# A change to a kernel

A Trainium2 kernel in raw Bass. Each change is traced through the code before it is run; then its result is given, and at the end why.

## The inputs

From the reference program:

~~~python
kernel_name = 'mk_conv_preact_d4_conv_nchw32_r2_b2d618'
~~~

The reference program's inputs, by name, type and shape:

~~~text
x: float32 [4, 32, 256, 256]
L0_conv_weight: float32 [32, 32, 3, 3]
L0_conv_bias: float32 [32]
L1_conv_weights1: float32 [32, 32, 32, 32]
L1_conv_weights2: float32 [32, 32, 32, 32]
L2_conv_conv_w: float32 [32, 32]
L2_conv_conv_b: float32 [32]
L3_conv_conv_w: float32 [1152, 201]
L3_conv_bn_gamma: float32 [1152]
L3_conv_bn_beta: float32 [1152]
L3_conv_bn_mean: float32 [1152]
L3_conv_bn_var: float32 [1152]
~~~

## The kernel

This version passes the check below. Parts that the changes do not touch are left out, as marked.

~~~python
import itertools
from contextlib import ExitStack
import concourse.bass as bass
from concourse import mybir
ALU = mybir.AluOpType
ACT = mybir.ActivationFunctionType
AX = mybir.AxisListType
F32 = mybir.dt.float32
BF16 = mybir.dt.bfloat16
F32R = mybir.dt.float32r
ds = bass.ds
B, C, H, W = 4, 32, 256, 256
P = 128
HO, WO = H // 2, W // 2
PW = WO + 2
IMG_N = (HO + 2) * PW
MODES = 32
RT = 4
NT = HO // RT
TILE = RT * WO
NPOOL = 5
KW = 52
TAPS3 = 9
FEAT = C * 3
EPS = 1e-5
NCH, CR = 8, 16
CN = CR * WO
L1PE = NT + 8 + 2
NPAIR = NT // 2
RP = 2 * RT
NBLK = HO // RP
UN = RT * PW
OUTS = [16 * (NT // 4 - (k > 1)) for k in range(4)]
ARENA = 26432
LINKS = 89
ADDS = 8 + 7
NADDS = ADDS * NPAIR
NTWO = 3 * NPAIR
WR_DONE = (1, 0, 4, 6, 2, 3, 5, 7)
WR_DVE = (1, 4, 6)
FR = RT + 1
FN = FR * PW
NSH = 6
MXR = 3 * 3 * 3 * WO
MXI = MXR // 3
NW5 = 15
MAXV = 127.0
MAGIC = 12582912.0
MAX_ROWS = [(i, jj) for i in range(3) for jj in range(3)]
CST = {}
_n = 0
for _name, _w in (("ident", 128), ("group", 128), ("dftw", 2 * 64), ("dfth", 4 * 128), ("phase", 128),
                  ("idfth", 256), ("idftw", 128), ("dcmask", 128), ("edges", 9 * 25), ("twice", 2 * 128)):
    CST[_name] = (_n, _n + _w)
    _n += _w
CST_N = _n
def shifts(radius, m, n):
    found = [(d, 2 * d + m - n + radius) for d in (-1, 0, 1)]
    found = [(d, k) for d, k in found if 0 <= k <= 2 * radius]
    return found[0][0], found[0][1], len(found)
def pool_adds(k, n):
    return n if k == 0 else 8 + n - (n >= 3)
def pool_windows(parity):
    return [(i * H // NPOOL - parity + 1) // 2 for i in range(NPOOL)]
def build(nc, x, w0, b0, w2, w2t, b2, mixw, w3a, w3b, bn, cst, out):
    with ExitStack() as ctx:
        def sb(name, n, dt=F32):
            return ctx.enter_context(nc.sbuf_tensor(name, [P, n], dt))
        def sem(name):
            return ctx.enter_context(nc.semaphore(name))
# ... lines 71 to 73 left out
        img = sb("img", IMG_N)
# ... lines 75 to 78 left out
        w2c = sb("w2c", P)
        w5 = [sb(f"w5_{n}", 9 * P, F32R) for n in range(4)]
        bnst = sb("bnst", NT * 6)
        small = sb("small", 288)
        psum = ctx.enter_context(nc.psum_tensor("psum", [P, 8, 512], F32))
        SMALL_BANK = 6
        gn_dram = nc.dram_tensor("gn_dram", (P, IMG_N), F32, kind="Internal").ap()
        bn_dram = nc.dram_tensor("bn_dram", (2, 9 * P), F32, kind="Internal").ap()
        mx_dram = nc.dram_tensor("mx_dram", (HO + 1, MXR), F32, kind="Internal").ap()
        grid = img[:, :].rearrange("p (r w) -> p r w", w=PW)
        def rows(r, n, c=1, w=WO):
            return grid[:, ds(r, n), c:c + w]
        def tile4(ap):
            return ap.rearrange("p (r w) -> p r w", w=WO)
        def cs(name, p0=0, p1=P):
            return consts[p0:p1, CST[name][0]:CST[name][1]]
        def wk(off, n, p0=0, p1=P):
            return work[p0:p1, off:off + n]
        used = [0]
        def col(n=1):
            used[0] += n
            assert used[0] <= 288
            return small[:, used[0] - n:used[0]]
# ... lines 102 to 116 left out
        def wkr(off, n):
            return workr[:, off:off + n]
# ... lines 119 to 153 left out
        TERMS = ((3, (4, 5)), (1, (6, 7)), (0, (0, 2)), (2, (1, 3)))
        pairs = img[:, :].rearrange("p (t two w) -> p t two w", two=2, w=PW)
        def tap_parts(taps, radius, quads):
            ts = taps.rearrange("p (dy dx n o) -> p dy dx n o", dy=3, dx=3, n=4)
            for m2, m1, n2, n1 in itertools.product(range(2), repeat=4):
                if 2 * m2 + m1 in quads:
                    dy, ky, ny = shifts(radius, m1, n1)
                    dx, kx, nx = shifts(radius, m2, n2)
                    yield (ts[:, dy + 1:dy + 1 + ny, dx + 1:dx + 1 + nx, 2 * n2 + n1, :], slice(64 * m2 + 32 * m1, 64 * m2 + 32 * m1 + 32),
                           slice(ky, ky + 2 * ny - 1, 2), slice(kx, kx + 2 * nx - 1, 2))
        fsp = psum[:, 4:6, :].rearrange("p a n -> p (a n)")[:, 0:25 * C].rearrange("p (ky kx o) -> p ky kx o", ky=5, kx=5)
        def urow(t, i):
            return t[:, UN * i:UN * i + UN].rearrange("p (r w) -> p r w", w=PW)
        r_t = [wk(4 * 9 * PW * k, 4 * 9 * PW) for k in range(2)]
        a_t = [wk(9360 + 9 * PW * k, 9 * PW) for k in range(2)]
        b_t = [wk(11700 + 10 * PW * k, 10 * PW) for k in range(2)]
# ... lines 170 to 173 left out
        xs = [[xp[p][:, TILE * k:TILE * k + TILE] for k in range(2)] for p in range(2)]
        pd_t = [wk(19972 + 512 * k, 512) for k in range(6)]
        acc_t = [wk(23044 + 512 * k, 512) for k in range(4)]
        mz = wkr(4680, 2 * MXI)
        mxt = wk(4680 + 2 * MXI, 512)
        mzq = mz.rearrange("p (m1 jj v w) -> p v m1 jj w", m1=2, jj=3, v=3)
        mxq = psum[:, 0, :].rearrange("p (m2 m1 w) -> p m1 m2 w", m2=2, m1=2)
        fps = psum[:, 6:8, :].rearrange("p a n -> p (a n)")[:, 0:FN]
        s_const, s_fill = sem("s_const"), sem("s_fill")
        s_xa = [sem(f"s_xa{k}") for k in range(2)]
        s_minmax, s_sums = sem("s_minmax"), sem("s_sums")
        s_mom0, s_mom0ps, s_var0, s_root0 = sem("s_mom0"), sem("s_mom0ps"), sem("s_var0"), sem("s_root0")
        s_amax, s_amaxps, s_adiag, s_adps = sem("s_amax"), sem("s_amaxps"), sem("s_adiag"), sem("s_adps")
        s_bnc, s_bnvar, s_bnroot, s_bnsc, s_bnd, s_bnrow, s_w3 = (
            sem("s_bnc"), sem("s_bnvar"), sem("s_bnroot"), sem("s_bnsc"), sem("s_bnd"), sem("s_bnrow"), sem("s_w3"))
        s_mx0, s_tail, s_guard = sem("s_mx0"), sem("s_tail"), sem("s_guard")
# ... lines 190 to 197 left out
        s_prodv, s_prod, s_mix, s_dup, s_ost, s_gz = sem("s_prodv"), sem("s_prod"), sem("s_mix"), sem("s_dup"), sem("s_ost"), sem("s_gz")
        s_inv, s_inva, s_invd, s_y1, s_x2 = sem("s_inv"), sem("s_inva"), sem("s_invd"), sem("s_y1"), sem("s_x2")
        s_pg, s_filt, s_fdiag, s_fsp, s_fbc, s_taps = (sem("s_pg"), sem("s_filt"), sem("s_fdiag"), sem("s_fsp"),
                                                       sem("s_fbc"), sem("s_taps"))
        s_conv2, s_x3, s_edge = sem("s_conv2"), sem("s_x3"), sem("s_edge")
        s_gn3 = sem("s_gn3")
        s_gnd = [sem(f"s_gnd{e}") for e in range(NCH)]
        s_mxp, s_mxr, s_mxz, s_mxd = sem("s_mxp"), sem("s_mxr"), sem("s_mxz"), sem("s_mxd")
        s_u, s_uh, s_ul, s_third, s_mid, s_sum2, s_sum1, s_clear, s_ones = (
            sem("s_u"), sem("s_uh"), sem("s_ul"), sem("s_third"), sem("s_mid"), sem("s_sum2"), sem("s_sum1"), sem("s_clear"), sem("s_ones"))
        s_ab3 = [sem(f"s_planes{k}") for k in range(2)]
        s_b0, s_gh, s_gl, s_shh, s_shl = (sem("s_shifted"), sem("s_gh"), sem("s_gl"), sem("s_shh"), sem("s_shl"))
        s_inr = [sem(f"s_inr{k}") for k in range(2)]
        s_odd = [sem(f"s_odd{k}") for k in range(2)]
        s_w5, s_parts, s_mxl = sem("s_w5"), sem("s_parts"), sem("s_mxl")
        s_half, s_fmax, s_two = sem("s_half"), sem("s_fmax"), sem("s_two")
        s_y3, s_pd, s_acc = sem("s_y3"), sem("s_pd"), sem("s_acc")
        s_out = [sem(f"s_out{k}") for k in range(4)]
        s_held, s_res, s_ident = sem("s_held"), sem("s_res"), sem("s_ident")
        def hold(eng, s, value):
            eng.wait_ge(s, value)
            eng.sem_inc(s_held, 1)
        V, A, G, T = nc.vector, nc.scalar, nc.gpsimd, nc.tensor
        sbk = psum[:, SMALL_BANK, :]
        class Chain:
            def __init__(self, eng, s, base):
                self.eng, self.s, self.base, self.n = eng, s, base, 0
            def __call__(self, ins):
                self.n += 1
                ins.then_inc(self.s, 1)
                self.eng.wait_ge(self.s, self.base + self.n)
        def load_maxima(eng, t8, p):
            eng.dma_start(xp[p][64:91, :].bitcast(F32).rearrange("p (r w) -> p r w", w=WO),
                          mx_dram.rearrange("r (n w) -> n r w", w=WO)[:, ds(t8, RP), :]).then_inc(s_odd[p], 16)
        block = ctx.enter_context(nc.Block())
        @block.sync
        def _(sp):
# ... lines 235 to 246 left out
            sp.wait_ge(s_fill, 4)
            sp.dma_start(mx_dram[0:1, 0:MXI], img[0:1, 0:MXI]).then_inc(s_mx0, 16)
            sp.wait_ge(s_mx0, 16)
            for b in range(B):
# ... lines 251 to 260 left out
                    if k == 4:
                        hold(sp, s_l1pe, b * L1PE + (NT + 10))
                    sp.dma_start(wr[k], mixw[:, 1024 * k:1024 * k + 1024]).then_inc(s_w[k], 16)
                for n, k in enumerate(WR_DONE):
                    hold(sp, s_mix, b * 16 + (n + 1))
                    sp.dma_start(wr[k], mixw[:, 1024 * (8 + k):1024 * (9 + k)]).then_inc(s_w[k], 16)
                byq = gn_dram.rearrange("(q c) n -> c q n", q=4)
                def load_planes(u8, k):
                    n9 = ds(u8 * PW, 9 * PW)
                    sp.dma_start(a_t[k][0:32, :], gn_dram[0:32, n9]).then_inc(s_ab3[k], 16)
                    sp.dma_start(b_t[k][0:32, PW:10 * PW], gn_dram[32:64, n9]).then_inc(s_ab3[k], 16)
                    sp.dma_start(a_t[k][64:128, :], gn_dram[0:64, n9]).then_inc(s_ab3[k], 16)
                    sp.dma_start(a_t[k][32:64, :], gn_dram[64:96, n9]).then_inc(s_ab3[k], 16)
                    sp.dma_start(b_t[k][32:64, PW:10 * PW], gn_dram[96:128, n9]).then_inc(s_ab3[k], 16)
                    sp.dma_start(b_t[k][64:128, PW:10 * PW], gn_dram[64:128, n9]).then_inc(s_ab3[k], 16)
                def load_pixels(u8, k):
                    for n in range(4):
                        sp.dma_start(r_t[k][32 * n:32 * n + 32, :].rearrange("p (q n) -> p q n", q=4),
                                     byq[:, :, ds(u8 * PW, 9 * PW)]).then_inc(s_inr[k], 16)
                def store_rows(e):
                    hold(sp, s_gn3, b * NCH + (e + 1))
                    r0 = 0 if e == 0 else 1 + CR * e
                    r1 = HO + 2 if e == NCH - 1 else 1 + CR * (e + 1)
                    sp.dma_start(gn_dram[:, r0 * PW:r1 * PW], img[:, r0 * PW:r1 * PW]).then_inc(s_gnd[e], 16)
                def load_next(i):
                    p = i % 2
                    if i < NPAIR - 2:
                        if i % 2 == 0:
                            hold(sp, s_gnd[i // 2 + 1], b * 16 + 16)
                        hold(sp, s_fmax, b * NT + (2 * i + 2))
                        load_planes(RP * (i + 2), p)
                    hold(sp, s_pd, b * (9 * NT) + (18 * i + 18))
                    load_maxima(sp, RP * (i + 1), (p + 1) % 2)
                    load_pixels(RP * (i + 1), (p + 1) % 2)
                store_rows(0)
                hold(sp, s_gnd[0], b * 16 + 16)
                load_planes(0, 0)
                load_pixels(0, 0)
                load_planes(RP, 1)
                store_rows(1)
                store_rows(2)
                hold(sp, s_ones, b * 2 + 2)
                hold(sp, s_mxd, b * 32 + 32)
                load_maxima(sp, 0, 0)
                for i in range(NPAIR - 1):
                    load_next(i)
                    if i % 2 == 1 and i // 2 + 3 < NCH:
                        store_rows(i // 2 + 3)
            for k in range(4):
                sp.wait_ge(s_out[k], B * OUTS[k] + 1)
            sp.wait_ge(s_tail, 16 + B * 32)
        @block.tensor
        def _(pe):
            def bank(n):
                return psum[:, n, :]
            def image_row(r):
                return img[:, r * PW + 1:r * PW + 1 + WO]
            pe.sem_inc(s_t0, 4)
            pe.wait_ge(s_const, 16 * 8)
            pe.wait_ge(s_mom0, 1)
            T.matmul(sbk[:, 0:8], cs("group"), st8, start=True, stop=True).then_inc(s_mom0ps, 1)
            pe.wait_ge(s_amax, 1)
            T.transpose(sbk[0:2, 128:256], amax2, cs("ident")).then_inc(s_amaxps, 1)
            pe.wait_ge(s_adiag, 1)
            T.matmul(sbk[:, 256:258], ones_row[0:2, :], adiag[0:2, :], start=True, stop=True).then_inc(s_adps, 1)
            def group_stats(b, g):
                pe.wait_ge(s_gnin, b * 3 + (g + 1))
                T.matmul(sbk[:, 0:2], cs("group"), mv, start=True, stop=True).then_inc(s_gnps, 1)
            for b in range(B):
                with pe.Fori(0, NCH) as e:
                    for v in range(4):
                        if v == 0:
                            pe.wait_ge(s_q, b * (NCH + 1) + e + 1)
                        if v == 3:
                            pe.wait_ge(s_q, b * (NCH + 1) + e + 2)
                        pe.wait_ge(s_t0, b * NT + e * 4 + (v + 1))
                        for s in range(9):
                            mm = T.matmul(bank(v), taps0[:, P * s:P * s + P],
                                          qgrid[:, ds(e * CR + (v * RT + s // 3), RT), s % 3:s % 3 + WO],
                                          start=(s == 0), stop=(s == 8))
                        mm.then_inc(s_conv0, 1)
                group_stats(b, 0)
                pe.wait_ge(s_x1, b * NT + (NT + 2))
# ... lines 344 to 397 left out
                for g in range(NT):
                    if g >= 4:
                        pe.wait_ge(s_x2, b * NT + (g - 3))
                    for r in range(RT):
                        mm = T.matmul(bank(2 + g % 4)[:, P * r:P * r + P], gsp[:, RT * g + r, :], cs("idftw"),
                                      start=True, stop=True)
                    mm.then_inc(s_y1, 1)
                group_stats(b, 1)
                pe.wait_ge(s_pg, b + 1)
# ... lines 407 to 409 left out
                for at, n in ((0, 512), (512, 288)):
                    mm = T.matmul(bank(4 + at // 512)[:, 0:n], w2c[0:C, :], fdiag[0:C, at:at + n], start=True, stop=True)
                mm.then_inc(s_fsp, 1)
                with pe.Fori(0, NBLK // 2) as j:
                    for p in range(2):
                        for i, (slot, banks) in enumerate(TERMS):
# ... lines 416 to 423 left out
                            for dx in range(3):
                                for n, (wt, part) in enumerate(((taps2h, uh[p]), (taps2h, ul[p]), (taps2l, uh[p]))):
                                    at = P * (3 * slot + dx)
                                    mm = T.matmul(bank(banks[p]), wt[:, at:at + P], urow(part, i)[:, :, dx:dx + WO],
                                                  start=(dx + n == 0), stop=(dx + n == 4))
                            mm.then_inc(s_conv2, 1)
                group_stats(b, 2)
                for g in range(NT):
                    if g % 4 == 0:
                        pe.wait_ge(s_gn3, b * NCH + (g // 4 + 1))
                    if g >= 4:
                        pe.wait_ge(s_mxr, b * NT + (g - 3))
                    for r in range(RT):
                        mm = T.transpose(bank(2 + g % 4)[:, P * r:P * r + P], image_row(RT * g + r + 1), cs("ident"))
                    mm.then_inc(s_mxp, 1)
                pe.wait_ge(s_mxr, b * NT + NT)
                for q in range(4):
                    mm = T.transpose(bank(0)[:, P * q:P * q + P], mxt[:, P * q:P * q + P], cs("ident"))
                mm.then_inc(s_mxp, 1)
                def features(j, v):
                    p, k = divmod(v, 2)
                    hi, lo = (t[k].rearrange("p (r w) -> p r w", w=PW)[:, 1:FR, 1:WO + 1] for t in (gh, gl))
                    pe.wait_ge(s_gl, b * NT + j * 4 + (v + 1))
                    pe.wait_ge(s_shh, b * (4 * NT) + j * 16 + (4 * v + 4))
                    pe.wait_ge(s_shl, b * (2 * NT) + j * 8 + (2 * v + 2))
                    return ((0, hi, P), (0, lo, P), (1, hi, P), (2, ys[k], P), (3, xs[p][k], 93))
                def product(m, n, terms, parts):
                    for i in parts:
                        wt, ft, kr = terms[i]
                        mm = T.matmul(bank(m % 6), w5[wt][0:kr, P * n:P * n + P], ft[0:kr], start=(i == 0), stop=(i == 4))
                    return mm
                def tile(j, v):
                    terms = features(j, v)
                    if v % 2 == 0:
                        pe.wait_ge(s_odd[v // 2], b * (16 * NT // 4) + j * 16 + 16)
                    for n in range(9):
                        m = 9 * v + n
                        pe.wait_ge(s_pd, b * (9 * NT) + j * 36 + (m + 13))
                        product(m, n, terms, range(5)).then_inc(s_y3, 1)
                terms = features(0, 0)
                pe.wait_ge(s_pd, b * (9 * NT) + 18)
                for n in range(6):
                    product(n, n, terms, range(4))
                pe.wait_ge(s_odd[0], b * (16 * NT // 4) + 16)
                for n in range(6):
                    product(n, n, terms, (4,)).then_inc(s_y3, 1)
                for n in range(6, 9):
                    pe.wait_ge(s_pd, b * (9 * NT) + (n + 13))
                    product(n, n, terms, range(5)).then_inc(s_y3, 1)
# ... lines 473 to 478 left out
        def _(act):
# ... lines 480 to 485 left out
            for b in range(B):
                for i in range(4):
                    act.wait_ge(s_xa[i % 2], b * 32 + (16 * (i // 2) + 16))
                    act.wait_ge(s_ident, b * 4 + (i + 1))
                    A.activation(junk[0], xa[i % 2], ACT.Identity, accum_out=sm[:, ds(b * 4 + i, 1)]).then_inc(s_ident, 1)
                    act.wait_ge(s_sums, b * 4 + (i + 2))
                    A.activation(junk[1], xa[i % 2], ACT.Square, accum_out=sq[:, ds(b * 4 + i, 1)]).then_inc(s_sums, 1)
            act.wait_ge(s_var0, 1)
            A.activation(sd0, ve0, ACT.Sqrt).then_inc(s_root0, 1)
            def root(b, g):
                act.wait_ge(s_ve, b * 3 + (g + 1))
                A.activation(sd, ve, ACT.Sqrt).then_inc(s_sd, 1)
            for b in range(B):
                act.wait_ge(s_ab, b + 1)
                def to_grid(e):
                    act.wait_ge(s_x[e], b * 16 + 16)
                    if e >= 2:
                        act.wait_ge(s_q, b * (NCH + 1) + (e - 1))
                    A.activation(tile4(ybuf[e % 2]), rows(1 + CR * e, CR), ACT.Identity,
                                 bias=ab[:, 1:2], scale=ab[:, 0:1]).then_inc(s_y, 1)
# ... lines 506 to 533 left out
                def sums1(n, t0, tiles):
                    act.wait_ge(s_x2, b * NT + (t0 + tiles))
                    src = rows(RT * t0 + 1, RT * tiles)
                    dst = unused[:, 0:TILE * tiles].rearrange("p (r w) -> p r w", w=WO)
                    act.wait_ge(s_sum1, b * 18 + (2 * n + 1))
                    A.activation(dst, src, ACT.Identity, accum_out=sm2[:, n:n + 1]).then_inc(s_sum1, 1)
                    act.wait_ge(s_sum1, b * 18 + (2 * n + 2))
                    A.activation(dst, src, ACT.Square, accum_out=sq2[:, n:n + 1]).then_inc(s_sum1, 1)
# ... lines 542 to 546 left out
                def high2(j, p, free=True):
                    for h in range(2):
                        act.wait_ge(s_u, b * (4 * NBLK) + j * 8 + (4 * p + 2 * h + 2))
                        if free:
                            act.wait_ge(s_conv2, b * (4 * NBLK) + j * 8 + (4 * p + 2 * h - 6))
                        half = slice(2 * UN * h, 2 * UN * h + 2 * UN)
                        A.activation(uh[p][:, half], ut[p][:, half], ACT.Identity, scale=(0.5 if h == 0 else 1.0)
                                     ).then_inc(s_uh, 1)
                def copy_third(j, p):
                    blk = 2 * j + p
                    act.wait_ge(s_conv2, b * (4 * NBLK) + (4 * blk + 2))
                    act.wait_ge(s_mid, b * (2 * NBLK) + (2 * blk + 4))
                    A.copy(third, psum[:, 6 + p, :]).then_inc(s_third, 1)
                def sums(j, p):
                    blk = 2 * j + p
                    act.wait_ge(s_edge, b * NBLK + (blk + 1))
                    r8 = rows(8 * blk + 1, RP)
                    act.wait_ge(s_sum2, b * (2 * NBLK) + 2 * blk + 1)
                    A.activation(unused[:, 0:2 * TILE].rearrange("p (r w) -> p r w", w=WO), r8, ACT.Identity,
                                 accum_out=sm2[:, ds(blk, 1)]).then_inc(s_sum2, 1)
                    act.wait_ge(s_sum2, b * (2 * NBLK) + 2 * blk + 2)
                    A.activation(unused[:, 0:2 * TILE].rearrange("p (r w) -> p r w", w=WO), r8, ACT.Square,
                                 accum_out=sq2[:, ds(blk, 1)]).then_inc(s_sum2, 1)
                act.wait_ge(s_x2, b * NT + NT)
                high2(0, 0, free=False)
# ... lines 572 to 593 left out
                sums(jl, 1)
                root(b, 2)
                act.wait_ge(s_rstd, b + 1)
                for e in range(NCH):
                    A.activation(rows(1 + CR * e, CR), rows(1 + CR * e, CR), ACT.Identity, bias=nmr, scale=rstd
                                 ).then_inc(s_gn3, 1)
                act.wait_ge(s_mxp, b * (NT + 1) + (NT + 1))
                for v in (0, 2):
                    A.copy(mzq[:, v, :, 1:3, :], mxq).then_inc(s_mxz, 1)
                    A.copy(mzq[:, v, :, 0, 1:WO], mxq[:, :, 1, 0:WO - 1]).then_inc(s_mxz, 1)
                act.wait_ge(s_mxz, b * 4 + 4)
                act.wait_ge(s_mxl, b * 2 + 2)
                act.wait_ge(s_guard, b * 3 + 3)
                act.dma_start(mx_dram[0:HO, MXI:MXR], mz.bitcast(F32)).then_inc(s_mxd, 16)
                act.dma_start(mx_dram[1:HO + 1, 0:MXI], mz[:, MXI:2 * MXI].bitcast(F32)).then_inc(s_mxd, 16)
                def shifted(j, p, k):
                    act.wait_ge(s_ab3[p], b * (96 * (NPAIR // 2)) + j * 96 + 96)
                    act.wait_ge(s_gl, b * NT + j * 4 + (2 * p + k))
                    at = RT * k * PW
                    A.copy(fps[0:64, :], b_t[p][0:64, at:at + FN]).then_inc(s_b0, 1)
                    A.copy(fps[64:128, :], b_t[p][64:128, PW + at - 1:PW + at - 1 + FN]).then_inc(s_b0, 1)
                def high(j, p, k, free=True):
                    act.wait_ge(s_fmax, b * NT + j * 4 + (2 * p + k + 1))
                    if free:
                        act.wait_ge(s_y3, b * (9 * NT) + j * 36 + (18 * p + 9 * k - 9))
                    A.copy(gh[k], fps).then_inc(s_gh, 1)
                def sides(t):
                    g = t.bitcast(F32).rearrange("p (r w) -> p r w", w=PW)
                    return g[32:64, 1:FR, 0:WO], g[96:128, 0:RT, 1:WO + 1]
                def side_high(j, p, k):
                    act.wait_ge(s_gh, b * NT + j * 4 + (2 * p + k + 1))
                    left, up = sides(gh[k])
                    for dst in (xs[p][k], ys[k]):
                        A.copy(tile4(dst[0:32, :]), left).then_inc(s_shh, 1)
                        A.copy(tile4(dst[32:64, :]), up).then_inc(s_shh, 1)
                def side_low(j, p, k):
                    act.wait_ge(s_gl, b * NT + j * 4 + (2 * p + k + 1))
                    left, up = sides(gl[k])
                    A.copy(tile4(ys[k][64:96, :]), left).then_inc(s_shl, 1)
                    A.copy(tile4(ys[k][96:128, :]), up).then_inc(s_shl, 1)
                def restore(j, v):
                    act.wait_ge(s_out[v % 4], b * OUTS[v % 4] + j * 16 + (16 * (v // 4) + 1))
                    A.activation(tile4(acc_t[v % 4]), rows(j * (4 * RT) + (v * RT + 1), RT),
                                 ACT.Identity, bias=mom[:, 0:1], scale=std).then_inc(s_res, 1)
                def store(j, v):
                    act.wait_ge(s_acc, b * NADDS + j * (2 * ADDS) + (v // 2 * ADDS + pool_adds(v % 2, 8) + 8))
                    act.dma_start(out[b, :, ds(j * (4 * TILE) + v * TILE, TILE)], acc_t[v % 4]).then_inc(s_out[v % 4], 16)
                act.wait_ge(s_tail, b * 32 + 16)
                act.wait_ge(s_guard, b * 3 + 3)
                for k in range(2):
                    shifted(0, 0, k)
                    high(0, 0, k, free=False)
                    side_high(0, 0, k)
                    restore(0, k)
                    side_low(0, 0, k)
                def step(j, p, more=True):
                    jn, pn = (j, 1) if p == 0 else (j + 1, 0)
                    if more:
                        shifted(jn, pn, 0)
                        high(jn, pn, 0)
                        side_high(jn, pn, 0)
                    restore(j, 2 * p + 2)
                    if more:
                        side_low(jn, pn, 0)
                        shifted(jn, pn, 1)
                    store(j, 2 * p)
                    if more:
                        high(jn, pn, 1)
                        side_high(jn, pn, 1)
                    restore(j, 2 * p + 3)
                    if more:
                        side_low(jn, pn, 1)
                    store(j, 2 * p + 1)
# ... lines 667 to 671 left out
        def _(pool):
# ... lines 673 to 679 left out
            pool.dma_start(bn_dram.rearrange("r (p n) -> p r n", n=TAPS3), bnsc.rearrange("p (r n) -> p r n", n=TAPS3)
                           ).then_inc(s_bnd, 16)
            G.memset(img[:, :], 0.0).then_inc(s_fill, 1)
            pool.wait_ge(s_bnd, 16)
            pool.dma_start(scale_row, bn_dram[0:1, :].to_broadcast([P, 9 * P])).then_inc(s_bnrow, 16)
# ... lines 685 to 712 left out
                def transform(j, p):
                    e0, e1 = (pairs[:, ds(j * 8 + (4 * p + d), RT), 0, :] for d in range(2))
                    o0, o1 = (pairs[:, ds(j * 8 + (4 * p + d), RT), 1, :] for d in range(2))
                    for i, (x0, x1, op) in enumerate(((o0, e1, ALU.add), (e1, o0, ALU.subtract),
                                                      (e0, e1, ALU.subtract), (o1, o0, ALU.subtract))):
                        if i % 2 == 0:
                            hold(pool, s_ul, b * (2 * NBLK) + j * 4 + (2 * p + i // 2 + 1))
                        G.tensor_tensor(urow(ut[p], i), x0, x1, op).then_inc(s_u, 1)
# ... lines 721 to 748 left out
        def _(v):
# ... lines 750 to 756 left out
            def rsqrt(link, r, var, root, t):
                link(V.reciprocal(r, root))
                link(V.tensor_tensor(t, r, r, ALU.mult))
                link(V.tensor_tensor(t, t, var, ALU.mult))
                link(V.tensor_scalar(t, t, -0.5, 1.5, ALU.mult, ALU.add))
                link(V.tensor_tensor(r, r, t, ALU.mult))
# ... lines 763 to 782 left out
            def by_batch(ap):
                return ap.rearrange("p (b i) -> p b i", i=4)
# ... lines 785 to 804 left out
            V.tensor_scalar(adiag[0:2, :], cs("ident", 0, 2)[:, 0:2], tmp1[0:2, :], None, ALU.mult).then_inc(s_adiag, 1)
# ... lines 806 to 829 left out
            for b in range(B):
                link = Chain(v, s_link, b * LINKS)
                def norm_start(g):
                    if g == 0:
                        link(V.bn_aggr(mv, bnst[:, :]))
                        link(V.tensor_tensor(tmp1, mv[:, 0:1], mv[:, 0:1], ALU.mult))
                        V.tensor_tensor(mv[:, 1:2], mv[:, 1:2], tmp1, ALU.add).then_inc(s_gnin, 1)
                    else:
                        link(V.tensor_reduce(mv, small_sums[:, :, 0:(9 if g == 1 else 16)], AX.X, ALU.add))
                        V.tensor_scalar(mv, mv, 1.0 / (HO * WO), None, ALU.mult).then_inc(s_gnin, 1)
                def norm_var(g):
                    v.wait_ge(s_gnps, b * 3 + (g + 1))
                    link(V.tensor_copy(mom, sbk[:, 0:2]))
                    link(V.tensor_tensor(tmp1, mom[:, 0:1], mom[:, 0:1], ALU.mult))
                    link(V.tensor_tensor(ve, mom[:, 1:2], tmp1, ALU.subtract))
                    V.tensor_scalar(ve, ve, 0.0, EPS, ALU.max, ALU.add).then_inc(s_ve, 1)
                def norm_root(g):
                    v.wait_ge(s_sd, b * 3 + (g + 1))
                    rsqrt(link, rstd, ve, sd, tmp1)
                def group_norm(g):
                    norm_start(g)
                    norm_var(g)
                    norm_root(g)
# ... lines 853 to 856 left out
                def quantise(e):
                    v.wait_ge(s_y, b * NCH + (e + 1))
                    V.tensor_scalar(ybuf[e % 2], ybuf[e % 2], MAXV, -MAXV, ALU.min, ALU.max).then_inc(s_clip, 1)
                    v.wait_ge(s_clip, b * NCH + (e + 1))
                    V.tensor_scalar(qgrid[:, 1 + CR * e:1 + CR * (e + 1), 1:WO + 1], tile4(ybuf[e % 2]),
                                    MAGIC, MAGIC, ALU.add, ALU.subtract).then_inc(s_q, 1)
# ... lines 863 to 930 left out
                def add_wave(j, k):
                    r = rows(j * (8 * RT) + (k * RT + 1), RT)
                    v.wait_ge(s_y1, b * NT + (j * 8 + (k + 1)))
                    V.tensor_tensor(r, tile4(psum[:, 2 + k % 4, :]), r, ALU.add).then_inc(s_x2, 1)
                def pool_width(j, l):
                    v.wait_ge(s_x2, b * NT + (j * 8 + 8))
                    return V.tensor_reduce(win[:, ds(j * 32 + HO * l, 32)],
                                           grid[:, ds(j * 32 + 1, 32), 1 + even[l]:1 + odd[l] + KW // 2], AX.X, ALU.add)
# ... lines 939 to 956 left out
                def pool_height(q, kk, h0):
                    return V.tensor_reduce(p25[q, 5 * kk:5 * kk + 5], wins[q, :, h0:h0 + KW // 2], AX.X, ALU.add)
# ... lines 959 to 970 left out
                def low2(j, p, halves=(0, 1)):
                    for h in halves:
                        hi, lo, t = (x[p][:, 2 * UN * h:2 * UN * h + 2 * UN] for x in (uh, ul, ut))
                        v.wait_ge(s_uh, b * (2 * NBLK) + (4 * j + 2 * p + h + 1))
                        if h == 0:
                            V.scalar_tensor_tensor(out=lo, in0=t, scalar=0.5, in1=hi.bitcast(F32),
                                                   op0=ALU.mult, op1=ALU.subtract).then_inc(s_ul, 1)
                        else:
                            V.tensor_tensor(lo, t, hi.bitcast(F32), ALU.subtract).then_inc(s_ul, 1)
# ... lines 980 to 997 left out
                def split_taps(k):
                    link(V.tensor_copy(hi[k], raw[k]))
                    V.tensor_tensor(lo[k], raw[k], hi[k].bitcast(F32), ALU.subtract).then_inc(s_taps, 1)
# ... lines 1001 to 1052 left out
                V.tensor_scalar(nmr, nmr, -1.0, None, ALU.mult).then_inc(s_rstd, 1)
                for k in range(2):
                    V.memset(b_t[k][:, 0:PW], 0.0).then_inc(s_guard, 1)
                    V.memset(xp[k][64:96, :].bitcast(F32), 1.0).then_inc(s_ones, 1)
                V.memset(mzq.bitcast(F32)[:, :, :, 0, 0:1], 0.0).then_inc(s_guard, 1)
                mx_rq = mxt.rearrange("p (q r) -> p r q", q=4)
                with v.Fori(0, NT // 4) as j:
                    for k in range(4):
                        v.wait_ge(s_mxp, b * (NT + 1) + j * 4 + (k + 1))
                        V.tensor_reduce(mx_rq[:, ds(j * (4 * RT) + k * RT, RT), :],
                                        psum[:, 2 + k, :].rearrange("p (r q c) -> p r q c", r=RT, q=4), AX.X, ALU.max
                                        ).then_inc(s_mxr, 1)
                def front(j, p, k, step):
                    base = b * NT + j * 4 + 2 * p + k
                    at = RT * k * PW
                    if step == 0:
                        v.wait_ge(s_b0, b * (2 * NT) + j * 8 + (4 * p + 2 * k + 2))
                        V.tensor_tensor(fps, fps, b_t[p][:, PW + at:PW + at + FN], ALU.max).then_inc(s_half, 1)
                    if step == 1:
                        v.wait_ge(s_half, base + 1)
                        V.tensor_tensor(fps, fps, a_t[p][:, at:at + FN], ALU.max).then_inc(s_fmax, 1)
                    if step == 2:
                        v.wait_ge(s_gh, base + 1)
                        V.tensor_tensor(gl[k], fps, gh[k].bitcast(F32), ALU.subtract).then_inc(s_gl, 1)
                def pair(j, p, more=True, first=False):
                    rv = r_t[p].rearrange("p (q r w) -> p q r w", q=4, w=PW)
                    v.wait_ge(s_inr[p], b * (32 * NPAIR) + j * 64 + 64)
                    for m in range(18):
                        k, n = divmod(m, 9)
                        i, jj = divmod(n, 3)
                        q, y0, x0 = 2 * (jj != 1) + (i != 1), int(i > 0) + RT * k, int(jj > 0)
                        v.wait_ge(s_y3, b * (9 * NT) + j * 36 + (18 * p + m + 1))
                        k6, n6 = divmod(m - 6, 9)
                        if n6 == 0:
                            v.wait_ge(s_two, b * NTWO + j * 6 + (3 * p + k6 + 4))
                        elif m == 0:
                            v.wait_ge(s_two, b * NTWO + j * 6 + (3 * p + 3))
                        elif k6 < 0:
                            v.wait_ge(s_acc, b * NADDS + j * (2 * ADDS) + (p * ADDS - ADDS + pool_adds(1, n6) + 8))
                        else:
                            v.wait_ge(s_acc, b * NADDS + j * (2 * ADDS) + (p * ADDS + pool_adds(k6, n6) + 8))
                        V.scalar_tensor_tensor(
                            out=tile4(pd_t[m % 6]), in0=tile4(psum[:, m % 6, :]), scalar=0.0,
                            in1=rv[:, q, y0:y0 + RT, x0:x0 + WO], op0=ALU.max, op1=ALU.mult).then_inc(s_pd, 1)
                        if m == 14:
                            v.wait_ge(s_pd, b * (9 * NT) + j * 36 + (18 * p + 32))
                            V.tensor_tensor(pd_t[13 % 6], pd_t[12 % 6], pd_t[13 % 6], ALU.add).then_inc(s_two, 1)
                        if n == 2:
                            v.wait_ge(s_pd, b * (9 * NT) + j * 36 + (18 * p + 9 * k + 20))
                            two = pd_t[(9 * k + 1) % 6]
                            V.tensor_tensor(two, pd_t[(9 * k) % 6], two, ALU.add).then_inc(s_two, 1)
                        jn, pn = (j, 1) if p == 0 else (j + 1, 0)
                        if m == 1 and not first:
                            front(j, p, 1, 2)
                        if more and m in (4, 6, 9):
                            front(jn, pn, 0, (4, 6, 9).index(m))
                        if more and m in (13, 15):
                            front(jn, pn, 1, (13, 15).index(m))
                v.wait_ge(s_mxz, b * 4 + 4)
                V.tensor_tensor(mzq[:, 1, :, 1:3, :], mxq, mzq[:, 0, :, 1:3, :].bitcast(F32), ALU.subtract
                                ).then_inc(s_mxl, 1)
                V.tensor_tensor(mzq[:, 1, :, 0, 1:WO], mxq[:, :, 1, 0:WO - 1], mzq[:, 0, :, 0, 1:WO].bitcast(F32),
                                ALU.subtract).then_inc(s_mxl, 1)
                for k in range(2):
                    for step in range(3):
                        front(0, 0, k, step)
                pair(0, 0, first=True)
                pair(0, 1)
                with v.Fori(1, NPAIR // 2 - 1) as j:
                    pair(j, 0)
                    pair(j, 1)
                pair(NPAIR // 2 - 1, 0)
# ... lines 1125 to 1127 left out
def _tables():
    import numpy as np
    t = np.zeros((P, CST_N), np.float64)
    def put(name, a):
        t[0:a.shape[0], CST[name][0]:CST[name][1]] = a
# ... lines 1133 to 1144 left out
    m2 = np.arange(2)[:, None]
# ... lines 1146 to 1148 left out
    put("phase", np.concatenate([np.tile(even, (64, 1)), np.tile(odd, (64, 1))]))
# ... lines 1150 to 1152 left out
    put("idftw", np.tile(np.concatenate([np.cos(a), np.sin(a)]), (2, 1)))
# ... lines 1154 to 1178 left out
def kernel(x, L0_conv_weight, L0_conv_bias, L1_conv_weights1, L1_conv_weights2, L2_conv_conv_w, L2_conv_conv_b,
# ... lines 1180 to 1183 left out
    def tiled(a, n):
        return np.tile(np.asarray(a), n)
    xj = np.asarray(x).reshape(B, C, HO, 2, WO, 2).transpose(0, 5, 3, 1, 2, 4).reshape(B, P, HO * WO)
    w0 = np.tile(np.asarray(L0_conv_weight).transpose(1, 2, 3, 0).reshape(C, 9 * C), (4, 1))
    w2 = np.tile(np.asarray(L2_conv_conv_w).transpose(1, 0), (4, 4))
    w2t = np.tile(np.asarray(L2_conv_conv_w), (1, 4))
    b0 = np.tile(np.asarray(L0_conv_bias).reshape(C, 1), (4, 1))
    b2 = np.tile(np.asarray(L2_conv_conv_b).reshape(C, 1), (4, 1))
    mw = np.concatenate([np.asarray(L1_conv_weights1), np.asarray(L1_conv_weights2)], 2)
    mw = mw.reshape(C, 2, 16, 2 * MODES, MODES).transpose(1, 3, 2, 4, 0).reshape(P, 16 * C * MODES)
    def columns(a):
        return a.reshape(a.shape[0], C, TAPS3, 2, 2).transpose(0, 2, 4, 3, 1).reshape(a.shape[0], -1)
# ... lines 1196 to 1204 left out
    for name, a in ins.items():
        a = np.ascontiguousarray(a)
        arrays[f"in_{name}"] = a
        args.append(nc.dram_tensor(f"in_{name}", a.shape, mybir.dt.from_np(a.dtype), kind="ExternalInput").ap())
    args.append(nc.dram_tensor("out_x", (B, P, HO * WO), F32, kind="ExternalOutput").ap())
# ... lines 1210 to 1213 left out
~~~

## The check

Each version is built for the chip and then run in the instruction-level simulator with its race detector on. The run must end, and the outputs must be finite and agree with the reference within bounds. A version can fail by a data race, a semaphore race, a deadlock, NaN or inf, wrong values, a read of memory that it has not written, or a refusal by the build. The simulator fills memory that was never written with NaN and refuses most reads of bytes that still belong to an earlier tile.

## Change 1, to the kernel above

~~~diff
--- before.py
+++ after.py
@@ -44,6 +44,7 @@
 MXR = 3 * 3 * 3 * WO
 MXI = MXR // 3
 NW5 = 15
+FIRST = (20, 21, 24)
 MAXV = 127.0
 MAGIC = 12582912.0
 MAX_ROWS = [(i, jj) for i in range(3) for jj in range(3)]
@@ -82,7 +83,6 @@
         small = sb("small", 288)
         psum = ctx.enter_context(nc.psum_tensor("psum", [P, 8, 512], F32))
         SMALL_BANK = 6
-        gn_dram = nc.dram_tensor("gn_dram", (P, IMG_N), F32, kind="Internal").ap()
         bn_dram = nc.dram_tensor("bn_dram", (2, 9 * P), F32, kind="Internal").ap()
         mx_dram = nc.dram_tensor("mx_dram", (HO + 1, MXR), F32, kind="Internal").ap()
         grid = img[:, :].rearrange("p (r w) -> p r w", w=PW)
@@ -201,7 +201,6 @@
                                                        sem("s_fbc"), sem("s_taps"))
         s_conv2, s_x3, s_edge = sem("s_conv2"), sem("s_x3"), sem("s_edge")
         s_gn3 = sem("s_gn3")
-        s_gnd = [sem(f"s_gnd{e}") for e in range(NCH)]
         s_mxp, s_mxr, s_mxz, s_mxd = sem("s_mxp"), sem("s_mxr"), sem("s_mxz"), sem("s_mxd")
         s_u, s_uh, s_ul, s_third, s_mid, s_sum2, s_sum1, s_clear, s_ones = (
             sem("s_u"), sem("s_uh"), sem("s_ul"), sem("s_third"), sem("s_mid"), sem("s_sum2"), sem("s_sum1"), sem("s_clear"), sem("s_ones"))
@@ -264,48 +263,41 @@
                 for n, k in enumerate(WR_DONE):
                     hold(sp, s_mix, b * 16 + (n + 1))
                     sp.dma_start(wr[k], mixw[:, 1024 * (8 + k):1024 * (9 + k)]).then_inc(s_w[k], 16)
-                byq = gn_dram.rearrange("(q c) n -> c q n", q=4)
                 def load_planes(u8, k):
                     n9 = ds(u8 * PW, 9 * PW)
-                    sp.dma_start(a_t[k][0:32, :], gn_dram[0:32, n9]).then_inc(s_ab3[k], 16)
-                    sp.dma_start(b_t[k][0:32, PW:10 * PW], gn_dram[32:64, n9]).then_inc(s_ab3[k], 16)
-                    sp.dma_start(a_t[k][64:128, :], gn_dram[0:64, n9]).then_inc(s_ab3[k], 16)
-                    sp.dma_start(a_t[k][32:64, :], gn_dram[64:96, n9]).then_inc(s_ab3[k], 16)
-                    sp.dma_start(b_t[k][32:64, PW:10 * PW], gn_dram[96:128, n9]).then_inc(s_ab3[k], 16)
-                    sp.dma_start(b_t[k][64:128, PW:10 * PW], gn_dram[64:128, n9]).then_inc(s_ab3[k], 16)
+                    sp.dma_start(a_t[k][0:32, :], img[0:32, n9]).then_inc(s_ab3[k], 16)
+                    sp.dma_start(b_t[k][0:32, PW:10 * PW], img[32:64, n9]).then_inc(s_ab3[k], 16)
+                    sp.dma_start(a_t[k][64:128, :], img[0:64, n9]).then_inc(s_ab3[k], 16)
+                    sp.dma_start(a_t[k][32:64, :], img[64:96, n9]).then_inc(s_ab3[k], 16)
+                    sp.dma_start(b_t[k][32:64, PW:10 * PW], img[96:128, n9]).then_inc(s_ab3[k], 16)
+                    sp.dma_start(b_t[k][64:128, PW:10 * PW], img[64:128, n9]).then_inc(s_ab3[k], 16)
                 def load_pixels(u8, k):
-                    for n in range(4):
-                        sp.dma_start(r_t[k][32 * n:32 * n + 32, :].rearrange("p (q n) -> p q n", q=4),
-                                     byq[:, :, ds(u8 * PW, 9 * PW)]).then_inc(s_inr[k], 16)
-                def store_rows(e):
-                    hold(sp, s_gn3, b * NCH + (e + 1))
-                    r0 = 0 if e == 0 else 1 + CR * e
-                    r1 = HO + 2 if e == NCH - 1 else 1 + CR * (e + 1)
-                    sp.dma_start(gn_dram[:, r0 * PW:r1 * PW], img[:, r0 * PW:r1 * PW]).then_inc(s_gnd[e], 16)
+                    for q in range(4):
+                        for n in range(4):
+                            sp.dma_start(r_t[k][32 * n:32 * n + 32, 9 * PW * q:9 * PW * (q + 1)],
+                                         img[32 * q:32 * q + 32, ds(u8 * PW, 9 * PW)]).then_inc(s_inr[k], 16)
                 def load_next(i):
                     p = i % 2
                     if i < NPAIR - 2:
                         if i % 2 == 0:
-                            hold(sp, s_gnd[i // 2 + 1], b * 16 + 16)
+                            hold(sp, s_gn3, b * NCH + (i // 2 + 2))
                         hold(sp, s_fmax, b * NT + (2 * i + 2))
                         load_planes(RP * (i + 2), p)
                     hold(sp, s_pd, b * (9 * NT) + (18 * i + 18))
                     load_maxima(sp, RP * (i + 1), (p + 1) % 2)
                     load_pixels(RP * (i + 1), (p + 1) % 2)
-                store_rows(0)
-                hold(sp, s_gnd[0], b * 16 + 16)
+                hold(sp, s_gn3, b * NCH + 1)
                 load_planes(0, 0)
                 load_pixels(0, 0)
                 load_planes(RP, 1)
-                store_rows(1)
-                store_rows(2)
                 hold(sp, s_ones, b * 2 + 2)
                 hold(sp, s_mxd, b * 32 + 32)
                 load_maxima(sp, 0, 0)
                 for i in range(NPAIR - 1):
                     load_next(i)
-                    if i % 2 == 1 and i // 2 + 3 < NCH:
-                        store_rows(i // 2 + 3)
+                for p in range(2):
+                    hold(sp, s_ab3[p], b * (96 * (NPAIR // 2)) + 96 * (NPAIR // 2))
+                    hold(sp, s_inr[p], b * (256 * (NPAIR // 2)) + 256 * (NPAIR // 2))
             for k in range(4):
                 sp.wait_ge(s_out[k], B * OUTS[k] + 1)
             sp.wait_ge(s_tail, 16 + B * 32)
@@ -597,15 +589,6 @@
                 for e in range(NCH):
                     A.activation(rows(1 + CR * e, CR), rows(1 + CR * e, CR), ACT.Identity, bias=nmr, scale=rstd
                                  ).then_inc(s_gn3, 1)
-                act.wait_ge(s_mxp, b * (NT + 1) + (NT + 1))
-                for v in (0, 2):
-                    A.copy(mzq[:, v, :, 1:3, :], mxq).then_inc(s_mxz, 1)
-                    A.copy(mzq[:, v, :, 0, 1:WO], mxq[:, :, 1, 0:WO - 1]).then_inc(s_mxz, 1)
-                act.wait_ge(s_mxz, b * 4 + 4)
-                act.wait_ge(s_mxl, b * 2 + 2)
-                act.wait_ge(s_guard, b * 3 + 3)
-                act.dma_start(mx_dram[0:HO, MXI:MXR], mz.bitcast(F32)).then_inc(s_mxd, 16)
-                act.dma_start(mx_dram[1:HO + 1, 0:MXI], mz[:, MXI:2 * MXI].bitcast(F32)).then_inc(s_mxd, 16)
                 def shifted(j, p, k):
                     act.wait_ge(s_ab3[p], b * (96 * (NPAIR // 2)) + j * 96 + 96)
                     act.wait_ge(s_gl, b * NT + j * 4 + (2 * p + k))
@@ -638,14 +621,26 @@
                 def store(j, v):
                     act.wait_ge(s_acc, b * NADDS + j * (2 * ADDS) + (v // 2 * ADDS + pool_adds(v % 2, 8) + 8))
                     act.dma_start(out[b, :, ds(j * (4 * TILE) + v * TILE, TILE)], acc_t[v % 4]).then_inc(s_out[v % 4], 16)
-                act.wait_ge(s_tail, b * 32 + 16)
-                act.wait_ge(s_guard, b * 3 + 3)
-                for k in range(2):
+                def prepare(k):
                     shifted(0, 0, k)
                     high(0, 0, k, free=False)
                     side_high(0, 0, k)
+                    side_low(0, 0, k)
+                act.wait_ge(s_tail, b * 32 + 16)
+                act.wait_ge(s_guard, b * 3 + 3)
+                prepare(0)
+                act.wait_ge(s_mxp, b * (NT + 1) + (NT + 1))
+                for v in (0, 2):
+                    A.copy(mzq[:, v, :, 1:3, :], mxq).then_inc(s_mxz, 1)
+                    A.copy(mzq[:, v, :, 0, 1:WO], mxq[:, :, 1, 0:WO - 1]).then_inc(s_mxz, 1)
+                act.wait_ge(s_mxz, b * 4 + 4)
+                act.wait_ge(s_mxl, b * 2 + 2)
+                act.wait_ge(s_guard, b * 3 + 3)
+                act.dma_start(mx_dram[0:HO, MXI:MXR], mz.bitcast(F32)).then_inc(s_mxd, 16)
+                act.dma_start(mx_dram[1:HO + 1, 0:MXI], mz[:, MXI:2 * MXI].bitcast(F32)).then_inc(s_mxd, 16)
+                prepare(1)
+                for k in range(2):
                     restore(0, k)
-                    side_low(0, 0, k)
                 def step(j, p, more=True):
                     jn, pn = (j, 1) if p == 0 else (j + 1, 0)
                     if more:
@@ -1056,12 +1051,6 @@
                     V.memset(xp[k][64:96, :].bitcast(F32), 1.0).then_inc(s_ones, 1)
                 V.memset(mzq.bitcast(F32)[:, :, :, 0, 0:1], 0.0).then_inc(s_guard, 1)
                 mx_rq = mxt.rearrange("p (q r) -> p r q", q=4)
-                with v.Fori(0, NT // 4) as j:
-                    for k in range(4):
-                        v.wait_ge(s_mxp, b * (NT + 1) + j * 4 + (k + 1))
-                        V.tensor_reduce(mx_rq[:, ds(j * (4 * RT) + k * RT, RT), :],
-                                        psum[:, 2 + k, :].rearrange("p (r q c) -> p r q c", r=RT, q=4), AX.X, ALU.max
-                                        ).then_inc(s_mxr, 1)
                 def front(j, p, k, step):
                     base = b * NT + j * 4 + 2 * p + k
                     at = RT * k * PW
@@ -1074,9 +1063,16 @@
                     if step == 2:
                         v.wait_ge(s_gh, base + 1)
                         V.tensor_tensor(gl[k], fps, gh[k].bitcast(F32), ALU.subtract).then_inc(s_gl, 1)
+                for n in range(NT):
+                    v.wait_ge(s_mxp, b * (NT + 1) + (n + 1))
+                    V.tensor_reduce(mx_rq[:, RT * n:RT * n + RT, :],
+                                    psum[:, 2 + n % 4, :].rearrange("p (r q c) -> p r q c", r=RT, q=4), AX.X, ALU.max
+                                    ).then_inc(s_mxr, 1)
+                    if n in FIRST:
+                        front(0, 0, 0, FIRST.index(n))
                 def pair(j, p, more=True, first=False):
                     rv = r_t[p].rearrange("p (q r w) -> p q r w", q=4, w=PW)
-                    v.wait_ge(s_inr[p], b * (32 * NPAIR) + j * 64 + 64)
+                    v.wait_ge(s_inr[p], b * (128 * NPAIR) + j * 256 + 256)
                     for m in range(18):
                         k, n = divmod(m, 9)
                         i, jj = divmod(n, 3)
@@ -1113,9 +1109,8 @@
                                 ).then_inc(s_mxl, 1)
                 V.tensor_tensor(mzq[:, 1, :, 0, 1:WO], mxq[:, :, 1, 0:WO - 1], mzq[:, 0, :, 0, 1:WO].bitcast(F32),
                                 ALU.subtract).then_inc(s_mxl, 1)
-                for k in range(2):
-                    for step in range(3):
-                        front(0, 0, k, step)
+                for step in range(3):
+                    front(0, 0, 1, step)
                 pair(0, 0, first=True)
                 pair(0, 1)
                 with v.Fori(1, NPAIR // 2 - 1) as j:
~~~

### Trace

1. Hunks, in order.
 - `FIRST = (20, 21, 24)` is added.
 - `gn_dram` and the eight `s_gnd` semaphores go.
 - sp: `load_planes` and `load_pixels` read `img`. `load_pixels` issues 16 DMAs instead of 4. `store_rows` goes. `load_next` holds on `s_gn3`. Final holds on `s_ab3` and `s_inr` are added.
 - act: the maxima block (`mxq` in bank 0, `mzq`, two `mx_dram` DMAs) moves behind a new `prepare(0)`. `prepare(1)` and the two restores follow it.
 - vector: the `Fori` over reductions is unrolled, with `front(0, 0, 0, step)` at n = 20, 21, 24 (fps, banks 6 and 7). The `s_inr` wait scales by 4. Only `front(0, 0, 1, ...)` remains after the `s_mxl` pair.

2. Are the `img` rows normalised before a DMA reads them? `rows(1 + CR * e, CR)` covers rows 16e+1 to 16e+16, columns 1 to 128, and increments `s_gn3` on completion.
 - `load_planes(0,0)` and `load_pixels(0,0)` read rows 0..8, and `load_planes(RP,1)` reads rows 8..16. All need e=0 only; the hold is `b*NCH + 1`.
 - i=0: planes at 16, rows 16..24, need e=1; the hold is 2.
 - i=1: rows 24..32, still e=1.
 - i=6: rows 64..72, need e=4; the hold is 6//2+2 = 5.
 - i=12: rows 112..120, need e=7; the hold is 8.
 - i=13: rows 120..128, covered.
 - Pixels at i=14: rows 120..128, behind the hold of 8 made at i=12.
 
 Each DMA's rows therefore lie inside finished chunks. Later chunks that ACT is still writing begin at the next row, so they are disjoint.

3. Row 0 and the guard columns: `rows` never writes them here, and the removed store copied the same `img` bytes (r0 = 0 for e = 0). `G.memset(img[:, :], 0.0)` increments `s_fill`, and sp executes `sp.wait_ge(s_fill, 4)` at the start. The direct read sees the bytes that the copy carried.

4. Layout and legality. `r_t[k]` has 4*9*130 = 4680 columns. The old view `(q n)` with `byq` put plane q at 1170q. The new destination `9 * PW * q:9 * PW * (q + 1)` on partitions 32n..32n+31, from `img[32 * q:32 * q + 32, ...]`, gives the same map. Source and destination slices each take partitions from dim 0 only, with contiguous F32 rows; the furthest element is row 128, inside `IMG_N` (130 rows).

5. Counts. One `load_pixels` gives 16*16 = 256. Calls: one at the start, plus i=0..14, 16 in all, 8 per slot, so 2048 per slot per batch. `pair` waits for `b*(128*16) + j*256 + 256`, and 128*16 = 2048. The final hold is b*2048 + 2048. `load_planes` gives 96; calls are 2 + 14 = 16, 8 per slot, 768 per batch; the hold is b*768 + 768. All agree.

6. Can the increments of two loads mix on one semaphore? The DMA page of the Trainium skill warns that only the full sum shows that data landed when several DMAs share a semaphore. A slot's pixel load at i follows `hold(sp, s_pd, ... 18i+18)`, so pair i, and before it pair i-1, the last user of that slot, had passed its full `s_inr` wait. A plane load at i follows `s_fmax` 2i+2, which lies behind ACT's `s_ab3` wait for that slot's previous load, and behind the reads of `a_t` and `b_t`. Every wait asks for the complete sum, so nothing mixes.

7. With `gn_dram` gone, `img` must survive until the last load is read. In the next batch `img` is overwritten. The last loads from it are `load_planes(120,1)` and `load_pixels(120,1)`. Both final holds require their full counts before sp passes on to the next batch. The instruction that reloads `img` (`s_x`) is in left-out lines; if it sits on another queue, the ordering cannot be seen. On sp it is closed by `hold(sp, s_inr[p], ...)`. These holds wait only on transfers already issued, so they cannot block.

8. Does the interleaving deadlock? For b=0:
 - ACT issues 8 `s_gn3`, waits `s_tail` 16 and `s_guard` 3. The vector memsets giving `s_guard` precede the reductions.
 - ACT's `shifted(0,0,0)` waits `s_ab3[0]` 96 and `s_gl` 0, writes fps, and raises `s_b0` to 2.
 - Vector reduces n=0..20 on PE alone (`s_mxp` n+1; PE needs `s_gn3` and `s_mxr` g-3). Step 0 waits `s_b0` 2. After n=21, step 1 raises `s_fmax` to 1.
 - ACT `high` waits `s_fmax` 1 and raises `s_gh`. `side_high` follows. Vector at n=24 waits `s_gh` 1 and raises `s_gl` to 1. `side_low` proceeds.
 - Vector finishes n=31, `s_mxr` = 32. PE does the four `mxt` transposes, `s_mxp` = 33. ACT writes `mzq`, `s_mxz` = 4. Vector writes `s_mxl` = 2. ACT issues the DMAs and enters `prepare(1)`.
 - Vector's `front(0,0,1,0)` waits `s_b0` 4, which `shifted(0,0,1)` supplies after `s_gl` 1.
 
 No cycle appears.

9. Is `s_tail` raised only later in the same batch? `OUTS` gives slots 2 and 3 one store fewer, and sp waits `16 + B*32`. The count fits two last stores of 16 per batch plus an initial 16; the increments are left out. The wait `b*32 + 16` keeps its value and now merely precedes ACT work that none of those prior-batch increments need.

10. PSUM conflicts: PE transposes use banks 2..5, then 0; fps uses 6 and 7. Within fps, ACT writes, then vector (after `s_b0`), then ACT reads (after `s_fmax`), then vector reads (after `s_gh`), then ACT rewrites (after `s_gl`). Older users, conv2 and `sbk`, finish before `s_rstd`, since vector's mean needs `s_gnps`, issued by PE after conv2. ACT waits `s_rstd` first. The PSUM page's rule on two engines in one bank is respected.

11. SBUF aliasing: `mz` and `mxt` span 4680..7496, inside `r_t[1]`. Its first load is `load_pixels(RP,1)`, behind `hold(sp, s_mxd, ...)` and `s_pd` 18. `prepare(0)` and Vector's `front(0, 0, 0, ...)` between them read `a_t`/`b_t`, which lie from 9360 up to 14300, and write into gh, gl, ys and xp, whose sizes total 1300+1300+1024+2048 = 5672, exactly the gap from 14300 to `pd_t` at 19972. Their offsets are left out. Side copies into `xs` use partitions 0..63, while the memset and `load_maxima` use 64 and up.

12. Unrolled reductions: `mx_rq[:, RT * n:RT * n + RT, :]` runs 0..3 to 124..127, and bank 2+n%4 matches PE's g%4. The order of `s_gl`, `s_gh`, `s_shh` and `s_shl` stays k=0 then k=1. `s_res` is still raised in the order restore(0,0), restore(0,1).

13. Weighing: no fault is found in the printed lines. The riskiest new access is the late DMA read of `img` against the next batch's reload, closed by the final `s_ab3` and `s_inr` holds provided the reload is issued by sp. The forecast is a pass, with a data race in the unseen reload as the remaining risk.

Verdict before the run: it passes the check (chance of passing: 85 in 100).

### Result

The version failed with a data race.

~~~text
PsumBankConflict: PSUM bank conflict (core 0): Activation READ(psum) and the earlier PE WRITE(psum) both use PSUM bank 0, partitions 0-31, and nothing orders them: the earlier instruction is PE instruction #1437 and engine Activation is only synchronized with PE instructions through #1436.
Prior Instruction I-3312 :  PE Matmult wait:S[s_pd]>=18 out=[dt.float32@psum_set:[[4096, 128], [1, 512]]] in=[dt.float32r@workr_49_set+14431:[[26432, 128], [130, 4], [1, 128]], dt.float32r@w5_0_set:[[1152, 128], [1, 128]]] start_tensor_calc=True stop_tensor_calc=False tile_size=(128, 128) tile_position=(0, 0) 
Current Instruction I-9489 : ACT TensorCopy wait:S[s_mxp]>=33 out=[dt.float32r@workr_49_set+5064:[[26432, 128], [1152, 2], [384, 2], [1, 128]]] in=[dt.float32@psum_set:[[4096, 128], [128, 2], [256, 2], [1, 128]]]  update:S[s_mxz]++1
~~~

## Trying a fix

ACT instruction I-9489, waiting for `s_mxp` 33, reads `mxq` in bank 0; PE instruction I-3312 (#1437), waiting for `s_pd` 18, is the first product, already writing bank 0. ACT knows PE only through #1436, the last `mxt` transpose. Step 10 missed this second use of bank 0. Formerly `front(0, 0, 0, ...)` followed the `s_mxl` pair, so `s_gl` 1 in `features(0, 0)` also proved the bank read. The change raises `s_gl` at n = 24, and `prepare(0)` supplies `s_shh` 4 and `s_shl` 2 before the copies. Vector's two `mxq` subtractions are exposed too. PE must therefore wait for all readers. `s_mxl` at b*2+2 covers Vector's reads, `s_mxz` at b*4+4 ACT's copies; waiting on PE keeps the early preparation.

~~~diff
--- before.py
+++ after.py
@@ -454,4 +454,6 @@
                         product(m, n, terms, range(5)).then_inc(s_y3, 1)
                 terms = features(0, 0)
+                pe.wait_ge(s_mxz, b * 4 + 4)
+                pe.wait_ge(s_mxl, b * 2 + 2)
                 pe.wait_ge(s_pd, b * (9 * NT) + 18)
                 for n in range(6):
~~~

Four ACT copies and two Vector subtractions per batch give exactly the counts awaited, so every `mxq` read precedes the first product. Neither needs a product: ACT needs `s_mxp` 33, already issued by PE, and Vector needs `s_mxz`. No cycle arises, and the next batch's increments come later on the same engines. The main remaining risk is the reload of `img` in left-out lines, which the first fault may have hidden; a pass is likely. Chance of passing: 83 in 100.

The patched version passed the check.

The run confirms that no reported fault remains in the simulator; the patched version was not run on a chip. The patch cures the fault and keeps the early preparation, and no run tested either wait alone: `s_mxl` 2 already follows `s_mxz` 4 on Vector. Products 1 to 5 write other banks but wait as well. Issuing n = 0 last in the first product loop, with the two waits just before it, could spare them (not run).

## Why change 1 failed

Bank 0 needs an order between its readers and PE's next write; the rule is the message's and the PSUM page's of the Trainium skill. A chip could be harmed: a collision, or maxima overwritten (not run).

The trace in hindsight. Step 10 went wrong: "PE transposes use banks 2..5, then 0" stops there, and its closing claim that the bank rule is respected was never tested for bank 0. Step 8 holds on deadlock, but it leaves PE at `s_mxp` = 33 without asking what it issues next, though its own run supplies the waits of `features(0, 0)`. Step 13 inherits the miss: the riskiest new access was not the late DMA read of `img` but the read of bank 0 beside the first product.

Step 6 misreads `s_pd`: 18i+18 does not show that pair i has passed its `s_inr` wait. In the first batch PE waits for 18 before the first product, and Vector's first increment in `pair` needs that product, so the count must start at 18 or more; the line that raises it is left out. The wait for 19 before product 6, which rewrites bank 0, guards Vector's read of product 0 only if the start is 18. The hold then covers pair i-1. That pair is the slot's last user, so the conclusion stands.

To carry over. When a producer step is moved earlier, list every wait its semaphore satisfies, and check which other accesses, in SBUF, PSUM or DRAM, that wait had incidentally ordered before what the consumer issues next. In PSUM, accesses by two engines to the same bank and quadrant count even at different addresses.
